# A change to a kernel

A Trainium2 kernel in Tile for eight cores. Each change is traced through the code before it is run; then its result is given, and at the end why.

## The inputs

From the reference program:

~~~python
kernel_name = 'mk_sandwich_d1_jaxref_r4_18d3f4'
~~~

The reference program's inputs, by name, type and shape, before any split over the cores:

~~~text
L0_attn_query: bfloat16 [8, 512, 256]
L0_attn_in_proj_w: bfloat16 [768, 256]
L0_attn_out_proj_w: bfloat16 [256, 256]
L0_ffn_Wq: bfloat16 [256, 256]
L0_ffn_Wk_c: bfloat16 [256, 64]
L0_ffn_Wv_c: bfloat16 [256, 64]
L0_ffn_Wk: bfloat16 [64, 256]
L0_ffn_Wv: bfloat16 [64, 256]
L0_ffn_Wo: bfloat16 [256, 256]
L0_ffn_W_shared_in: bfloat16 [256, 1024]
L0_ffn_W_shared_out: bfloat16 [512, 256]
L0_ffn_W1_shared: bfloat16 [256, 1024]
L0_ffn_W2_experts: bfloat16 [8, 512, 256]
L0_ffn_Wg_gate: bfloat16 [256, 2]
L0_ffn_We_gate: bfloat16 [256, 8]
L0_ffn_group_bias: bfloat16 [2]
L0_ffn_expert_bias: bfloat16 [8]
L0_ffn_norm1_w: bfloat16 [256]
L0_ffn_norm2_w: bfloat16 [256]
~~~

## The kernel

This version passes the check below. Parts that the changes do not touch are left out, as marked.

~~~python
import numpy as np
from concourse import mybir
import concourse.bass as bass
F32 = mybir.dt.float32
BF = mybir.dt.bfloat16
ACT = mybir.ActivationFunctionType
ALU = mybir.AluOpType
AX = mybir.AxisListType
T, D, H, DH, NB = 512, 256, 16, 16, 4
GROUPS = [list(range(8))]
OKLIM = 1024
PT = 5
def input_shard_spec():
    return {"L0_attn_query": (("core_a", "core_b", "hbm"), None, None)}
def _consts():
    p = np.arange(128)
    d = p % 16
    f = 10000.0 ** (-(2.0 * (d // 2)) / 16.0)
    ang = f[:, None] * np.arange(T)[None, :]
    cos = np.cos(ang)
    sin = np.sin(ang) * np.where(d % 2 == 0, 1.0, -1.0)[:, None]
    even = ((p % 32) < 16).astype(np.float64)
    perm = np.arange(128).reshape(2, 4, 16).transpose(1, 0, 2).ravel()
    small = np.concatenate([np.eye(128), np.eye(128)[:, perm], even[:, None], 1 - even[:, None]], 1)
    big = np.concatenate([cos, sin], 1)
    return small.astype(np.float32), big.astype(np.float32)
BIAS = dict(V=0.0, S=0.0, G=0.0)
PRIO = None
PICKS = {}
TANH = [(0, 2)]
class Sched:
    def __init__(self, pools, warm=None):
        self.t = dict.fromkeys(("PE", "S", "V", "G"), 0.0)
        self.pools = {k: dict(make=f, free=[0.0] * n, n=0) for k, (n, f) in pools.items()}
        self.ev, self.threads, self.warm, self.table = {}, [], warm, "exp"
        self.gone = 0
    def add(self, gen, prio, at=0.0):
        self.threads.append(dict(g=gen, prio=PRIO[len(self.threads) + self.gone] if PRIO else prio, at=at, req=None, new=True, k=0, n=len(self.threads) + self.gone))
    def _switch(self, r):
        return 1.3 if len(r) > 4 and r[4] != self.table else 0.0
    def _start(self, th):
        r = th["req"]
        if r[0] == "op":
            return max(th["at"], self.t[r[1]]) + self._switch(r)
        if r[0] == "wait":
            return None if r[1] not in self.ev else max(th["at"], self.ev[r[1]])
        at, off = th["at"], {}
        for k in r[1]:
            p = self.pools[k]
            f = p["free"][(p["n"] + off.get(k, 0)) % len(p["free"])]
            if f is None:
                return None
            off[k] = off.get(k, 0) + 1
            at = max(at, f)
        return at
    def _finish(self, at, path):
        for eng, dur in path:
            at = max(at, self.t[eng]) + dur + 0.08 + BIAS[eng]
        return at
    def _next(self, th, val=None):
        try:
            r = next(th["g"]) if th["new"] else th["g"].send(val)
            th["new"] = False
            while r[0] in ("set", "free", "pick"):
                val = None
                if r[0] == "set":
                    self.ev[r[1]] = th["at"]
                elif r[0] == "pick":
                    th["k"] += 1
                    val = PICKS.get((th["n"], th["k"]))
                    if val is None:
                        val = min(range(len(r[1])), key=lambda n: self._finish(th["at"], r[1][n]))
                else:
                    p = self.pools[r[1]]
                    p["free"][r[2][0]] = th["at"]
                r = th["g"].send(val)
            th["req"] = r
        except StopIteration:
            self.threads.remove(th)
            self.gone += 1
    def run(self, until=None):
        for th in list(self.threads):
            if th["req"] is None:
                self._next(th)
        while self.threads and (until is None or not all(u in self.ev for u in until)):
            done = False
            for th in list(self.threads):
                if th["req"][0] == "wait" and th["req"][1] in self.ev:
                    th["at"] = max(th["at"], self.ev[th["req"][1]])
                    self._next(th)
                    done = True
            if done:
                continue
            best = None
            for th in self.threads:
                st = self._start(th)
                if st is not None:
                    if th["req"][0] == "alloc":
                        st = max(st, self.t[th["req"][2]])
                    key = (st + 0.02 * th["prio"], th["n"])
                    if best is None or key < best[0]:
                        best = (key, th, st)
            assert best is not None, "deadlock: " + str([(th["n"], th["req"]) for th in self.threads])
            _, th, st = best
            r = th["req"]
            if r[0] == "alloc":
                got = []
                for k in r[1]:
                    p = self.pools[k]
                    slot = p["n"] % len(p["free"])
                    th["at"] = max(th["at"], p["free"][slot])
                    p["free"][slot] = None
                    p["n"] += 1
                    got.append((slot, p["make"]()))
                self._next(th, got)
                if th in self.threads and th["req"][0] == "op":
                    self._do(th)
            else:
                self._do(th)
    def _do(self, th):
        _, eng, dur = th["req"][:3]
        st = max(th["at"], self.t[eng])
        st += self._switch(th["req"])
        if len(th["req"]) > 4:
            self.table = th["req"][4]
        if eng == "PE" and self.warm and len(th["req"]) > 3:
            self.warm(th["req"][3], min(6, int((st - self.t[eng]) / 0.35)))
        self.t[eng] = st + dur
        th["at"] = st + dur + (0.2 if eng == "PE" else 0.08)
        self._next(th)
def drive(gen, pools):
    val = None
    try:
        r = next(gen)
        while True:
            val = [(0, pools[k][1]()) for k in r[1]] if r[0] == "alloc" else 0 if r[0] == "pick" else None
            r = gen.send(val)
    except StopIteration:
        pass
def kernel(tc, ins, outs):
    nc = tc.nc
    V, S, G, PE = nc.vector, nc.scalar, nc.gpsimd, nc.tensor
# ... lines 143 to 147 left out
    with (
        tc.tile_pool(name="w", bufs=1) as wp,
        tc.tile_pool(name="a", bufs=1) as ap,
        tc.tile_pool(name="r", bufs=2) as rp,
        tc.tile_pool(name="ps", bufs=3, space=bass.MemoryType.PSUM) as psS,
        tc.tile_pool(name="po", bufs=2, space=bass.MemoryType.PSUM) as psO,
    ):
        cache = {}
        def W(name, shape, dt=F32):
            if name not in cache:
                cache[name] = wp.tile(shape, dt, name=name)
            return cache[name]
        def psA(dt=F32, n=1024):
            return psS.tile([128, n], dt, name="s1", tag="s1")
        def psB(dt=F32, n=512):
            return psO.tile([128, n], dt, name="o1", tag="o1")
        wz = W("wz", [128, 512], BF)
        V.memset(wz[:], 0.0)
        def keep_warm(ps, n):
            for _ in range(n):
                PE.matmul(ps, lhsT=wz[:, 0:128], rhs=wz[:], start=True, stop=True)
# ... lines 169 to 180 left out
        nc.sync.dma_start(out=wo[:], in_=i["L0_attn_out_proj_w"][:, :].rearrange("(m p) d -> p m d", p=128))
        def wload(name, key, eng):
            src = i[key]
            kc = src.shape[0] // 128
            t = W(name, [128, kc, src.shape[1]], BF)
            eng.dma_start(out=t[:], in_=src[:, :].rearrange("(k p) n -> p k n", p=128))
            return t
# ... lines 188 to 214 left out
        n2 = W("n2", [128, D], BF)
# ... lines 216 to 227 left out
        def stats(src_ap, mv):
            st = rp.tile([128, 6], F32, name="st", bufs=4)
            V.bn_stats(st[:], src_ap)
            V.bn_aggr(mv, st[:])
        def headperm(dst, src, eng):
            o = dst.rearrange("p (c j a d) -> p a c j d", c=2, j=4, a=2)
            s_ = src.rearrange("p (c a j d) -> p a c j d", c=2, j=4, a=2)
            for a in range(2):
                eng.tensor_copy(o[:, a], s_[:, a])
# ... lines 237 to 254 left out
        def prep_wo():
            (h, ps), = yield ("alloc", "A", "PE")
            yield ("op", "PE", 0.4)
            for kc in range(2):
                for m in range(2):
                    PE.matmul(ps[:, kc * 256 + m * 128:kc * 256 + m * 128 + 128], lhsT=wo[:, m, kc * 128:kc * 128 + 128], rhs=idb,
                              start=(kc == 0 and m == 0), stop=(kc == 1 and m == 1), skip_group_check=True)
            yield ("op", "S", 0.48)
            S.activation(woT[:].rearrange("p k n -> p (k n)"), ps[:, 0:512], ACT.Copy)
            yield ("free", "A", (h,))
            yield ("set", "wo")
        def prep_wq():
            for kc in range(2):
                yield ("op", "G", 0.46)
                headperm(wqp[:, kc, :], wq[:, kc, :], G)
            yield ("op", "G", 0.46)
            headperm(wkp[:], wk[:], G)
            yield ("set", "wq")
        def prep_wg():
            yield ("op", "G", 0.28)
            G.tensor_copy(wg[:], wgb[:])
            G.tensor_copy(gbf[:], gb[:])
            yield ("set", "wg")
# ... lines 278 to 291 left out
        on = xn
# ... lines 293 to 300 left out
        yT = W("yT", [128, 2, T])
# ... lines 302 to 305 left out
        cmp = W("cmp", [128, NB, 64])
        cmp2 = W("cmp2", [128, NB, 64])
        lt = W("lt", [128, 64])
# ... lines 309 to 312 left out
        junk = wk
        yo = W("yo", [128, NB, D], BF)
        PASSES = ((0, 0), (1, 0), (0, 1))
        H0, H1, B2, B3 = (0, 2), (2, 2), (2, 1), (3, 1)
        cols = lambda R: slice(R[0] * 128, (R[0] + R[1]) * 128)
        tsl = lambda R: slice(R[0], R[0] + R[1])
        blocks = lambda R: range(R[0], R[0] + R[1])
        hs = lambda hb: slice(hb * 256, hb * 256 + 256)
        hp = lambda hb: (2 * hb, 2 * hb + 1)
        def view2(ps):
            return ps.rearrange("p (a n) -> p a n", a=2)
        def rms_stats(slot, a, R):
            for t in blocks(R):
                stats(a[:, t, :], mv[:, slot, t, :])
            m = mv[:, slot, tsl(R), :]
            V.tensor_mul(m[:, :, 0:1], m[:, :, 0:1], m[:, :, 0:1])
            V.tensor_add(m[:, :, 1:2], m[:, :, 1:2], m[:, :, 0:1])
        dve = lambda n: 0.07 + n / 960
        act = lambda n: 0.03 + n * 0.00094
        mmb = lambda n: n * 0.00052
        POW = 0.6
        def rstd(slot, var, R, eps):
            dst = rs[:, slot, tsl(R)]
            V.tensor_scalar(dst, var, eps, None, ALU.add)
            yield ("op", "G", POW)
            G.tensor_tensor(dst, dst, mh4[:, 0:R[1]], ALU.pow)
        pool_tt = lambda n: 0.12 + n * 0.00195
        def either(*opts):
            k = yield ("pick", [[o[0:2]] for o in opts])
            yield ("op", opts[k][0], opts[k][1])
            opts[k][2]()
        def flip_split(src_, hi, lo, R):
            (h, pst), = yield ("alloc", "B", "PE")
            yield ("op", "PE", mmb(2048 * R[1] // 2), pst)
            ps = pst[:, 0:256 * R[1]]
            for kc in range(2):
                for n, t in enumerate(blocks(R)):
                    b = (kc * R[1] + n) * 128
                    PE.transpose(ps[:, b:b + 128], src_[:, t, kc * 128:kc * 128 + 128], idf)
            yield ("op", "S", act(256 * R[1]))
            S.activation(hi[:, :, cols(R)], view2(ps), ACT.Copy)
            yield ("op", "V", dve(256 * R[1]))
            V.tensor_sub(lo[:, :, cols(R)], view2(ps), hi[:, :, cols(R)])
            yield ("free", "B", (h,))
        def qk_job(idx, mms, c, R):
            qk, kk = qks[idx], kks[idx]
            m = 128 * R[1]
            todo = sorted(((n, kq, w, v) for kq in range(2) for n, (w, v) in enumerate(mms(kq))), key=lambda z: z[0:2])
            last = {kq: max(z[0] for z in todo if z[1] == kq) for kq in range(2)}
            (ht, (t, r)), (h, pst) = yield ("alloc", "TB", "PE")
            yield ("op", "PE", mmb(m * len(todo)), pst)
            ps = pst[:, 0:2 * m]
            for i_, (n, kq, w, v) in enumerate(todo):
                PE.matmul(ps[:, kq * m:kq * m + m], lhsT=w, rhs=v, start=(i_ == 0), stop=(n == last[kq]), skip_group_check=True)
            yield ("op", "V", dve(4 * m))
            t4 = t[:, :, 0:2 * m].rearrange("p a (b n) -> p a b n", b=2)
            V.tensor_tensor(t4, view2(ps).unsqueeze(1).to_broadcast([128, 2, 2, m]),
                            rope[:, :, cols(R)].unsqueeze(2).to_broadcast([128, 2, 2, m]), ALU.mult)
            yield ("free", "B", (h,))
            yield ("op", "V", dve(2 * m) + 0.05)
            V.stream_shuffle(t[:, 1, 0:2 * m], t[:, 1, 0:2 * m], [p ^ 1 for p in range(32)])
            rr, ta, tb_ = r[:, 0:2 * m], t[:, 0, 0:2 * m], t[:, 1, 0:2 * m]
            yield from either(("V", dve(2 * m) + 0.05, lambda: V.tensor_add(rr, ta, tb_)),
                              ("G", pool_tt(2 * m), lambda: G.tensor_add(rr, ta, tb_)))
            r2 = view2(rr)
            hi, lo = qk[:, 0, c, :, cols(R)], qk[:, 1, c, :, cols(R)]
            yield from either(("V", dve(m), lambda: V.tensor_copy(hi, r2)), ("S", act(2 * m), lambda: S.activation(hi, r2, ACT.Copy)))
            yield from either(("V", dve(2 * m), lambda: V.tensor_sub(lo, r2, hi)), ("G", pool_tt(2 * m), lambda: G.tensor_sub(lo, r2, hi)))
            yield ("free", "T", (ht,))
            kr = qk[:, :, c, 0, cols(R)]
            for par, mask in ((0, mE), (1, mO)):
                dst = kk[:, c, par, :, cols(R)]
                yield from either(("V", dve(m * 0.75), lambda: V.tensor_scalar(dst, kr, mask, None, ALU.mult)),
                                  ("S", act(2 * m) + 0.1, lambda: S.activation(dst, kr, ACT.Copy, scale=mask)))
                yield ("set", ("kO" if par else "kE", idx, R, c))
        def proj_x(ps, w2c, R):
            n = 0
            for s_ in (xh, xl):
                for kc in range(2):
                    PE.matmul(ps, lhsT=w2c(kc), rhs=s_[:, kc, cols(R)], start=(n == 0), stop=(n == 3))
                    n += 1
        def proj_tok(pst, lhs, w, R):
            ps = pst[:, 0:256 * R[1]]
            for i_, t in enumerate(blocks(R)):
                n = 0
                for kc in range(2):
                    for s_ in lhs:
                        PE.matmul(ps[:, i_ * 256:i_ * 256 + 256], lhsT=s_[:, kc, t * 128:t * 128 + 128], rhs=w(kc),
                                  start=(n == 0), stop=(n == 2 * len(lhs) - 1))
                        n += 1
            return ps.rearrange("p (t n) -> p t n", n=256)
        def put_v(idx, ps, R):
            o_, a = vas[idx][:, tsl(R), :, 0:16], ps.rearrange("p t (h d) -> p t h d", h=H)
            n = 256 * R[1]
            yield from either(("S", act(n), lambda: S.activation(o_, a, ACT.Copy)), ("V", dve(n), lambda: V.tensor_copy(o_, a)))
        def ln1(R):
            yield ("op", "V", 0.6 * R[1] + 0.07)
            for t in blocks(R):
                stats(x[:, t, :], mv[:, 0, t, :])
            yield from rstd(0, mv[:, 0, tsl(R), 1], R, 1e-5)
            for t in blocks(R):
                yield ("op", "V", 0.33)
                V.tensor_scalar(xn[:, t, :], x[:, t, :], mv[:, 0, t, 0:1], rs[:, 0, t:t + 1], ALU.subtract, ALU.mult)
            yield from flip_split(xn, xh, xl, R)
            yield ("set", ("x1h", R))
        def x_mms(w2c, R):
            return [(w2c(kc), s_[:, kc, cols(R)]) for s_ in (xh, xl) for kc in range(2)]
        def q1(R, c):
            yield ("wait", ("x1h", R))
            yield ("wait", ("wqk", 0))
            yield ("wait", ("wqk", 1))
            yield from qk_job(0, lambda kq: x_mms(lambda kc: wT[:, kc, 1 - kq, c * 128:c * 128 + 128], R), c, R)
        def v1(R):
            yield ("wait", ("x1h", R))
            yield ("wait", ("wv", 0))
            yield ("wait", ("wv", 1))
            (h, pst), = yield ("alloc", "B", "PE")
            yield ("op", "PE", mmb(1024 * R[1]), pst)
            ps = proj_tok(pst, (xh, xl), lambda kc: wT[:, kc, 2, :], R)
            yield from put_v(0, ps, R)
            yield ("free", "B", (h,))
            yield ("set", ("v", 0, R))
# ... lines 435 to 449 left out
        def v2(R):
            m = 128 * R[1]
            yield ("wait", ("kv", R))
            (h, pst), = yield ("alloc", "B", "PE")
            yield ("op", "PE", mmb(2 * m), pst)
            ps = pst[:, 0:2 * m].rearrange("p (t n) -> p t n", n=256)
            for n, t in enumerate(blocks(R)):
                PE.matmul(ps[:, n, :], lhsT=kvs[:, 1, t * 128:t * 128 + 128], rhs=wv[:], start=True, stop=True)
            yield from put_v(1, ps, R)
            yield ("free", "B", (h,))
            yield ("set", ("v", 1, R))
        def q2(R, c):
            def mms(kq):
                if kq:
                    return x_mms(lambda kc: wqp[:, kc, c * 128:c * 128 + 128], R)
                return [(wkp[:, c * 128:c * 128 + 128], kvs[:, 0, cols(R)])]
            yield ("wait", ("kv", R))
            yield ("wait", "wq")
            yield from qk_job(1, mms, c, R)
        def tail(idx, cs, R):
            k, w = 8 * len(cs), 128 * len(cs)
            for g in range(2 * len(cs)):
                yield ("wait", ("o", idx, R if idx == 0 or R == H0 else H1, 2 * cs[0] + g))
            (h, pst), = yield ("alloc", "B", "PE")
            yield ("op", "PE", mmb(1024 * R[1] * len(cs)), pst)
# ... lines 475 to 487 left out
        def tails(idx, R):
            for cs in ([(0,), (1,)] if R[1] == 2 else [(0, 1)]):
                yield from tail(idx, cs, R)
            yield ("set", ("on", idx, R))
        def post1(R):
            yield from flip_split(on, oh, ol, R)
            yield ("wait", "wo")
            (h, pst), = yield ("alloc", "B", "PE")
            yield ("op", "PE", mmb(1024 * R[1]), pst)
# ... lines 497 to 504 left out
            for n, t in enumerate(blocks(R)):
                stats(x1[:, t, :], mv[:, 2, t, :])
            V.scalar_tensor_tensor(nm[:, tsl(R)], mv[:, 1, tsl(R), 0], -1.0, rs[:, 1, tsl(R)], ALU.mult, ALU.mult)
            yield ("free", "B", (h,))
            yield from rstd(2, mv[:, 2, tsl(R), 1], R, 1e-5)
            for t in blocks(R):
                yield ("op", "V", 0.33)
                V.tensor_scalar(src[:, t, :], x1[:, t, :], mv[:, 2, t, 0:1], rs[:, 2, t:t + 1], ALU.subtract, ALU.mult)
        def post2(R):
            yield from flip_split(on, oh, ol, R)
            (h, pst), = yield ("alloc", "B", "PE")
            yield ("op", "PE", mmb(1024 * R[1]), pst)
            a = proj_tok(pst, (oh, ol), lambda kc: wo2[:, kc, :], R)
            yield ("op", "V", dve(256 * R[1]))
            V.tensor_add(y[:, tsl(R), :], a, src[:, tsl(R), :])
            yield ("free", "B", (h,))
            yield ("op", "V", 0.6 * R[1] + 0.5)
            rms_stats(3, y, R)
            yield from rstd(3, mv[:, 3, tsl(R), 1], R, 1e-6)
            for t in blocks(R):
                yield ("op", "V", 0.35)
                V.scalar_tensor_tensor(y[:, t, :], y[:, t, :], rs[:, 3, t:t + 1], n1[:], ALU.mult, ALU.mult)
            (h, pst), = yield ("alloc", "B", "PE")
            yield ("op", "PE", mmb(1024 * R[1]), pst)
            ps = pst[:, 0:256 * R[1]]
            for kc in range(2):
                for n, t in enumerate(blocks(R)):
                    b = (kc * R[1] + n) * 128
                    PE.transpose(ps[:, b:b + 128], y[:, t, kc * 128:kc * 128 + 128], idf)
            yield ("op", "S", act(256 * R[1]))
            S.activation(yb[:, :, cols(R)], view2(ps), ACT.Copy)
            yield ("set", ("yb", R))
            yield ("op", "V", dve(256 * R[1]))
            V.tensor_copy(yT[:, :, cols(R)], view2(ps))
            yield ("free", "B", (h,))
            yield ("set", ("yT", R))
        def router(R):
            n2_ = R[1]
            yield ("wait", ("yT", R))
            yield ("wait", "wg")
            (h, rps), = yield ("alloc", "B", "PE")
            yield ("op", "PE", 0.3 * n2_)
            for n, t in enumerate(blocks(R)):
                for kc in range(2):
                    PE.matmul(rps[:, n * 16:n * 16 + 10], lhsT=yT[:, kc, t * 128:t * 128 + 128], rhs=wg[:, kc, :],
                              start=(n == 0 and kc == 0), stop=(n == n2_ - 1 and kc == 1), skip_group_check=True)
            l_ = lg[:, tsl(R), :]
            yield ("op", "V", 1.5)
            V.tensor_add(l_, rps[:, 0:16 * n2_].rearrange("p (t e) -> p t e", e=16)[:, :, 0:10], gbf[:].unsqueeze(1).to_broadcast([128, n2_, 10]))
            yield ("free", "B", (h,))
            pen, one, el, ex, rank, wr = (rt[:, k, tsl(R), :] for k in range(6))
            in0, mx, den, gd, gn = (one[:, :, k:k + 1] for k in range(5))
            V.tensor_tensor(in0, l_[:, :, 0:1], l_[:, :, 1:2], ALU.is_ge)
            V.tensor_scalar(pen[:, :, 0:4], in0.to_broadcast([128, n2_, 4]), 1e30, -1e30, ALU.mult, ALU.add)
            V.tensor_scalar(pen[:, :, 4:8], in0.to_broadcast([128, n2_, 4]), -1e30, None, ALU.mult)
            V.tensor_add(el, l_[:, :, 2:10], pen)
            V.tensor_reduce(mx, el, AX.X, ALU.max)
            V.tensor_sub(ex, el, mx.to_broadcast([128, n2_, 8]))
            V.tensor_sub(gd, l_[:, :, 0:1], l_[:, :, 1:2])
            V.scalar_tensor_tensor(gn, gd, -1.0, gd, ALU.mult, ALU.min)
            yield ("op", "S", 0.3, None, "exp")
            S.activation(ex, ex, ACT.Exp)
            S.activation(gn, gn, ACT.Exp)
            yield ("op", "V", 2.4)
            for t in blocks(R):
                e_ = rt[:, 2, t, :]
                a_i = e_.unsqueeze(2).to_broadcast([128, 8, 8])
                a_j = e_.unsqueeze(1).to_broadcast([128, 8, 8])
                V.tensor_tensor(cmp[:, t, :].rearrange("p (i j) -> p i j", j=8), a_j, a_i, ALU.is_gt)
                V.tensor_tensor(cmp2[:, t, :].rearrange("p (i j) -> p i j", j=8), a_j, a_i, ALU.is_equal)
            V.tensor_mul(cmp2[:, tsl(R), :], cmp2[:, tsl(R), :], lt[:].unsqueeze(1).to_broadcast([128, n2_, 64]))
            V.tensor_add(cmp[:, tsl(R), :], cmp[:, tsl(R), :], cmp2[:, tsl(R), :])
            V.tensor_reduce(rank, cmp[:, tsl(R), :].rearrange("p t (i j) -> p t i j", j=8), AX.X, ALU.add)
            V.tensor_reduce(den, ex, AX.X, ALU.add)
            V.scalar_tensor_tensor(den, gn, 1.0, den, ALU.add, ALU.mult)
            V.reciprocal(den, den)
            V.scalar_tensor_tensor(wr, rank, 2.0, ex, ALU.is_lt, ALU.mult)
            V.tensor_mul(wr, wr, den.to_broadcast([128, n2_, 8]))
            yield ("set", ("wr", R))
        def glu(R, which, m):
            w = (wsi, w1)[which]
            q = 128 * R[1]
            yield ("wait", ("yb", R))
            (hu, u), (h, ps) = yield ("alloc", "UA", "PE")
            yield ("op", "PE", mmb(8 * q))
            for half in range(2):
                for mm in range(2):
                    col = half * 512 + (m + mm) * 128
                    for kc in range(2):
                        PE.matmul(ps[:, half * 512 + mm * q:half * 512 + mm * q + q], lhsT=w[:, kc, col:col + 128],
                                  rhs=yb[:, kc, cols(R)], start=(kc == 0), stop=(kc == 1))
            a, b, u2 = ps[:, 0:2 * q], view2(ps[:, 512:512 + 2 * q]), u[:, 0:2 * q]
            dst = hT[:, which, m:m + 2, cols(R)]
            if R in TANH:
                yield ("op", "S", act(2 * q))
                S.activation(u2, a, ACT.Tanh, scale=0.5)
                yield ("op", "V", dve(2 * q) + 0.07)
                V.scalar_tensor_tensor(u2, u2, 1.0, a, ALU.add, ALU.mult)
                yield ("op", "V", dve(2 * q) + 0.07)
                V.scalar_tensor_tensor(dst, view2(u2), 0.5, b, ALU.mult, ALU.mult)
            else:
                yield ("op", "S", act(2 * q), None, "silu")
                S.activation(u2, a, ACT.Silu)
                yield ("op", "V", dve(2 * q))
                V.tensor_mul(dst, b, view2(u2))
            yield ("free", "A", (h,))
            yield ("free", "U", (hu,))
            yield ("set", ("h", R, which, m))
        def shared(R, t):
            yield ("wait", ("yT", R))
            for m in (0, 2):
                yield ("wait", ("h", R, 0, m))
            (he, e), (h, ps) = yield ("alloc", ("GE", "B"), "PE")
            yield ("op", "PE", mmb(1024))
            for k in range(4):
                PE.matmul(ps[:, 0:256], lhsT=hT[:, 0, k, t * 128:t * 128 + 128], rhs=wso[:, k, :], start=(k == 0), stop=(k == 3))
            yield ("op", "S", act(256))
            S.activation(e[:], ps[:, 0:256], ACT.Copy)
            yield ("free", "B", (h,))
            yield ("op", "G", 0.68)
            G.tensor_add(y[:, t, :], y[:, t, :], e[:])
            yield ("free", "GE", (he,))
            yield ("set", ("sh", t))
        def experts(R, t, e4):
            for m in (0, 2):
                yield ("wait", ("h", R, 1, m))
            yield ("wait", ("wr", R))
            (h, ps), = yield ("alloc", "A", "PE")
            yield ("op", "PE", mmb(4096))
# ... lines 634 to 638 left out
            if e4:
                yield ("wait", ("sh", t))
                yield ("wait", ("ex", t, 0))
            for n in range(4):
                k = 0 if e4 == 0 and n == 0 else (yield ("pick", [[("V", 0.4)], [("S", act(256) + 0.1), ("G", 0.68)]]))
                if k:
                    (he, e), = yield ("alloc", ("GE",), "S")
                    yield ("op", "S", act(256) + 0.1)
                    S.activation(e[:], ps[:, n * 256:n * 256 + 256], ACT.Copy, scale=wcol(n))
                    yield ("op", "G", 0.68)
                    G.tensor_add(y[:, t, :], y[:, t, :], e[:])
                    yield ("free", "GE", (he,))
                else:
                    yield ("op", "V", 0.4)
                    if e4 == 0 and n == 0:
                        V.tensor_scalar(acc[:, t, :], ps[:, n * 256:n * 256 + 256], wcol(n), None, ALU.mult)
                    else:
                        V.scalar_tensor_tensor(acc[:, t, :], ps[:, n * 256:n * 256 + 256], wcol(n), acc[:, t, :], ALU.mult, ALU.add)
            yield ("free", "A", (h,))
            yield ("set", ("ex", t, e4))
        def last(t):
            yield ("wait", ("sh", t))
            yield ("wait", ("ex", t, 0))
            yield ("wait", ("ex", t, 4))
            a = acc[:, t, :]
            (hz, z), = yield ("alloc", "Z", "V")
            yield ("op", "V", 0.35)
            V.tensor_add(a, a, y[:, t, :])
            m6, q = mv[:, 6, t, :], rs[:, 4, t:t + 1]
            yield ("op", "V", 0.97)
            V.tensor_mul(z[:], a, n2[:])
            stats(z[:], m6)
            yield ("op", "S", 0.45)
            S.activation(junk[:], a, ACT.Square, accum_out=q)
            yield ("op", "V", 0.2)
            V.tensor_scalar(q, q, 1e-5 / D, 1e-11, ALU.mult, ALU.add)
            V.tensor_add(q, q, m6[:, 1:2])
            yield ("op", "G", 0.5)
            G.tensor_tensor(q, q, mh4[:, 0:1], ALU.pow)
            yield ("op", "V", 0.75)
            V.tensor_scalar(z[:], z[:], m6[:, 0:1], q, ALU.subtract, ALU.mult)
            V.scalar_tensor_tensor(yo[:, t, :], z[:], nm[:, t:t + 1], x1[:, t, :], ALU.add, ALU.add)
            yield ("free", "Z", (hz,))
            yield ("set", ("yo", t))
        def segs1(R):
            if R == H0:
                return [(0, 0, 256, 0), (1, 128, 128, 256)]
            t = R[0]
            return [(t, t * 128, 128, 0), (t - 1, t * 128, 128, 128), (t - 2, t * 128, 121, 256)]
        def segs2(R, kp):
            return [(2 * kp, R[0] * 128, 256, 0), (2 * kp + 1, R[0] * 128, 256, 256)]
        def step(idx, g, R, segs, needs, v_needs, first=True, final=True):
            qk, kk, va = qks[idx], kks[idx], vas[idx]
            c, par = g // 2, g % 2
            n = segs[-1][3] + segs[-1][2]
            for r_ in needs:
                yield ("wait", ("kO" if par else "kE", idx, r_, c))
            (hp_, pt), (h0, s0), (h1, s1) = yield ("alloc", "PAA", "PE")
            yield ("op", "PE", mmb(3 * n) + 0.15)
            sts = (s0, s1)
            for kb, q0, m, off in segs:
                for pi, (a, b) in enumerate(PASSES):
                    for j in range(4):
                        r = slice(32 * j, 32 * j + 32)
                        PE.matmul(sts[j // 2][:, j % 2 * 512 + off:j % 2 * 512 + off + m], lhsT=kk[r, c, par, a, kb * 128:kb * 128 + 128],
                                  rhs=qk[r, b, c, 1, q0:q0 + m], start=(pi == 0), stop=(pi == 2))
            for j, hh in ((0, h0), (2, h1)):
                yield ("op", "S", act(2 * n), None, "exp")
                o_, a = pt[:, j:j + 2, 0:n], view2(sts[j // 2][:])[:, :, 0:n]
                if idx == 0:
                    S.activation(o_, a, ACT.Exp, scale=0.25)
                else:
                    S.activation(o_, a, ACT.Exp, scale=0.25, bias=shift)
                yield ("free", "A", (hh,))
            if idx == 0:
                for kb, q0, m, off in segs:
                    d0 = q0 - kb * 128
                    if d0 == 0:
                        yield ("op", "G", 0.58)
                        z = pt[:, :, off:off + 128]
                        G.affine_select(z, z, pattern=[[0, 4], [1, 128]], compare_op=ALU.is_ge, fill=0.0, base=0, channel_multiplier=-1)
                    c0 = max(0, 250 - d0)
                    if c0 < m:
                        yield ("op", "G", 0.07 + 0.004 * (m - c0))
                        z = pt[:, :, off + c0:off + m]
                        G.affine_select(z, z, pattern=[[0, 4], [-1, m - c0]], compare_op=ALU.is_ge, fill=0.0,
                                        base=249 - d0 - c0, channel_multiplier=1)
            for r_ in v_needs:
                yield ("wait", ("v", idx, r_))
            if not first:
                yield ("wait", ("o1", idx, R, g))
            (ho, o), = yield ("alloc", "B", "PE")
            yield ("op", "PE", mmb(4 * n))
            for si, (kb, q0, m, off) in enumerate(segs):
                for j in range(4):
                    c0 = q0 - R[0] * 128
                    PE.matmul(o[32 * j:32 * j + 32, c0:c0 + m], lhsT=va[:, kb, 4 * g + j, :], rhs=pt[:, j, off:off + m],
                              start=(si == 0), stop=(si == len(segs) - 1), skip_group_check=True)
            yield ("free", "P", (hp_,))
            dst = osb[:, g, cols(R)]
            if first:
                yield from either(("V", dve(128 * R[1]), lambda: V.tensor_copy(dst, o[:, 0:128 * R[1]])),
                                  ("S", act(128 * R[1]), lambda: S.activation(dst, o[:, 0:128 * R[1]], ACT.Copy)))
            else:
                yield ("op", "V", dve(128 * R[1]))
                V.tensor_add(dst, o[:, 0:128 * R[1]], dst)
            yield ("free", "B", (ho,))
            yield ("set", ("o" if final else "o1", idx, R, g))
        def attention_safe(idx, band):
            qk, kk, va = qks[idx], kks[idx], vas[idx]
            for g in range(4):
                c, par = g // 2, g % 2
                for j in range(4):
                    r = slice(32 * j, 32 * j + 32)
                    h = 4 * g + j
                    for tb in range(NB):
# ... lines 755 to 758 left out
                        p = rp.tile([128, 4, T], F32, name="pt", bufs=PT)
# ... lines 760 to 765 left out
                        mx = rp.tile([128, 1], F32, name="mx")
# ... lines 767 to 776 left out
                        rc = rp.tile([128, 1], F32, name="rc")
                        V.reciprocal(rc[:], o[:, 16:17])
                        V.tensor_scalar(on[:, tb, h * 16:h * 16 + 16], o[:, 0:16], rc[:], None, ALU.mult)
        def ffn_threads(R):
            ts = [glu(R, w, m) for w in range(2) for m in (0, 2)] + [router(R)]
            for t in blocks(R):
                ts += [shared(R, t), experts(R, t, 0), experts(R, t, 4), last(t)]
            return ts
        pools = {
            "A": (3, psA), "B": (2, psB),
            "P": (PT, lambda: rp.tile([128, 4, T], F32, name="pt", bufs=PT)),
            "T": (2, lambda: (rp.tile([128, 2, 512], F32, name="t"), rp.tile([128, 512], F32, name="r"))),
            "U": (2, lambda: rp.tile([128, 512], F32, name="u")),
            "GE": (3, lambda: rp.tile([128, D], F32, name="ge", bufs=3)),
            "Z": (2, lambda: rp.tile([128, D], F32, name="z")),
        }
        def front_safe():
            seq = lambda *gs: [drive(g, pools) for g in gs]
            for R in (H0, H1):
                seq(ln1(R), q1(R, 0), v1(R), q1(R, 1))
            attention_safe(0, True)
            for R in (H0, H1):
                seq(post1(R), kv2(R), q2(R, 0), v2(R), q2(R, 1))
            attention_safe(1, False)
            for R in (H0, H1):
                seq(post2(R))
                seq(*ffn_threads(R))
        def chain(*gens):
            for g in gens:
                yield from g
        def sender(t):
            yield ("wait", ("yo", t))
            yield ("op", "G", 0.2)
            send(t)
        def front():
            S.activation(idbp[:], sm[:, 0:256], ACT.Copy)
            keep_warm(psB()[:], 8)
            sc = Sched(pools, keep_warm)
            sc.t.update(PE=4.0, S=3.5, V=3.3, G=3.3)
            sc.pools["B"]["n"] = 1
            sc.add(ln1(H0), 0, 3.3)
            for kc in range(2):
                sc.add(prep_in(kc), 2, 4.4)
            sc.add(ln1(H1), 30, 3.3)
            sc.add(q1(H0, 0), 1)
            sc.add(v1(H0), 3)
            sc.add(q1(H0, 1), 8)
            sc.add(q1(H1, 0), 12)
            sc.add(v1(H1), 13)
            sc.add(q1(H1, 1), 14)
            sc.add(prep_wo(), 50, 14)
            sc.add(prep_wq(), 50, 16)
            sc.add(prep_wg(), 60, 25)
            for g in range(4):
                sc.add(step(0, g, H0, segs1(H0), [H0], [H0]), 10 + g)
            for k, R in enumerate((B2, B3)):
                for g in range(4):
                    sc.add(step(0, g, R, segs1(R), [H0, H1], [H0, H1]), 20 + 4 * k + g)
            KEYS = [[H0], [B2, B3]]
            for R, pr in ((H0, 8), (B2, 12), (B3, 10)):
                sc.add(chain(tails(0, R), post1(R), kv2(R)), pr)
                sc.add(q2(R, 0), pr + 1)
                sc.add(v2(R), pr + 2)
                sc.add(q2(R, 1), pr + 3)
            for g in range(4):
                sc.add(step(1, g, H0, segs2(H0, 0), [H0], [H0], True, False), 40 + g)
                sc.add(step(1, g, H0, segs2(H0, 1), [H0, B2, B3], [B2, B3], False, True), 44 + g)
            for g in range(4):
                sc.add(step(1, g, H1, segs2(H1, 0), [H0, B2, B3], [H0], True, False), 50 + 2 * g)
                sc.add(step(1, g, H1, segs2(H1, 1), [H0, B2, B3], [B2, B3], False, True), 51 + 2 * g)
            for R, pr in ((H0, 45), (B2, 40), (B3, 42)):
                sc.add(chain(tails(1, R), post2(R)), pr)
            for R, pr in ((H0, 60), (B2, 70), (B3, 80)):
                for n, th in enumerate(ffn_threads(R)):
                    sc.add(th, pr + (0 if n < 5 else n - 4))
            sc.run([("on", 1, B2), ("on", 1, B3)])
            with open_link() as link[0]:
                check_sums()
                for t in range(NB):
                    sc.add(sender(t), 0)
                sc.run()
        def check_sums():
            rlf = rl[:].rearrange("p a t k -> p (a t k)")
            okt = W("okt", [128, 128])
            V.tensor_scalar(okt[:], rlf, 1e-30, None, ALU.is_ge)
            V.scalar_tensor_tensor(okt[:], rlf, 1e25, okt[:], ALU.is_le, ALU.mult)
            okc = W("okc", [128, 1])
            V.tensor_reduce(okc[:], okt[:], AX.X, ALU.min)
            cc = link[0]
            recv = cc.sems[NB]
            inc = cc.remote_dma_broadcast_einops(oka[:], okc[:], remote_sem=recv, repeat="R p f -> S p R f")
            cc.wait_inc(recv, inc, acquire=[oka[:]])
        link = [None]
        def open_link():
            return tc.collective(replica_groups=GROUPS, shared_outs=[oka[:], ek[:]], sems=NB + 1)
        def send(t):
            cc = link[0]
            recv = cc.sems[t]
            inc = cc.remote_dma_broadcast_einops(every[:, t], yo[:, t, :], remote_sem=recv, repeat="R p f -> S p R f")
            cc.wait_inc(recv, inc, acquire=[every[:, t]])
            nc.sync.dma_start(out=out[:, t * 128:t * 128 + 128, :].rearrange("r p d -> p r d"), in_=every[:, t])
        every = ek[:].rearrange("p (t r d) -> p t r d", t=NB, r=8)
        oka = W("oka", [128, 8, 1])
        with tc.manual_schedule(engines={mybir.EngineType.PE, mybir.EngineType.DVE, mybir.EngineType.Activation, mybir.EngineType.Pool}):
# ... lines 881 to 885 left out
            fl = psB()
            PE.matmul(fl[0:1, 0:1], lhsT=okr[:], rhs=ones[:], start=True, stop=True)
            oki = W("oki", [1, 1], mybir.dt.int32)
            V.tensor_copy(oki[:], fl[0:1, 0:1])
# ... lines 890 to 897 left out
~~~

## The check

Each version is built for the chip and then run in the instruction-level simulator with its race detector on. The run must end, and the outputs must be finite and agree with the reference within bounds. A version can fail by a data race, a semaphore race, a deadlock, NaN or inf, wrong values, a read of memory that it has not written, or a refusal by the build. The simulator fills memory that was never written with NaN and refuses most reads of bytes that still belong to an earlier tile. Tile gives a tile its slot at its first write; tiles of one tag take their slots in the order in which the code first writes them, while other ready work may be reordered; a deadlock over slots is found when the kernel is built. The race detector takes semaphore waits and drains, with what follows from them, as order. Queue order serves between TensorE's matmuls and transposes, except in the row-tile case below; on another engine it does not order a compute instruction's write after an earlier compute instruction's read, whatever the distance. It also counts as data races, when nothing orders them, two engines on one PSUM bank and 32-partition quadrant, reads included; two matmuls from different row tiles of one tiling mode into one bank and quadrant; and two Pool instructions in which different Q7 cores both read or both write the same 16 partitions, the cores being counted from each operand's start partition. A wait on an engine's compute instruction covers its earlier compute instructions. Most reads of SBUF or PSUM bytes last written under another tensor's name are refused, padding included.

## Change 1, to the kernel above

~~~diff
--- before.py
+++ after.py
@@ -24,27 +24,29 @@
     small = np.concatenate([np.eye(128), np.eye(128)[:, perm], even[:, None], 1 - even[:, None]], 1)
     big = np.concatenate([cos, sin], 1)
     return small.astype(np.float32), big.astype(np.float32)
-BIAS = dict(V=0.0, S=0.0, G=0.0)
+BIAS = dict(V=0.49, S=0.4, G=0.72)
 PRIO = None
 PICKS = {}
-TANH = [(0, 2)]
+TANH = []
+LATENCY = dict(PE=0.2, S=0.13, V=0.13, G=0.09)
 class Sched:
     def __init__(self, pools, warm=None):
         self.t = dict.fromkeys(("PE", "S", "V", "G"), 0.0)
         self.pools = {k: dict(make=f, free=[0.0] * n, n=0) for k, (n, f) in pools.items()}
         self.ev, self.threads, self.warm, self.table = {}, [], warm, "exp"
-        self.gone = 0
+        self.gone, self.ready, self.parked = 0, [], {}
     def add(self, gen, prio, at=0.0):
-        self.threads.append(dict(g=gen, prio=PRIO[len(self.threads) + self.gone] if PRIO else prio, at=at, req=None, new=True, k=0, n=len(self.threads) + self.gone))
+        self.threads.append(dict(g=gen, prio=PRIO[len(self.threads) + self.gone] if PRIO else prio, at=at, req=None, new=True, k=0, last=None, n=len(self.threads) + self.gone))
     def _switch(self, r):
         return 1.3 if len(r) > 4 and r[4] != self.table else 0.0
+    def _at(self, th, eng=None):
+        last = th["last"]
+        return th["at"] + (0.0 if last is None else 0.1 if last == eng else LATENCY[last])
     def _start(self, th):
         r = th["req"]
         if r[0] == "op":
-            return max(th["at"], self.t[r[1]]) + self._switch(r)
-        if r[0] == "wait":
-            return None if r[1] not in self.ev else max(th["at"], self.ev[r[1]])
-        at, off = th["at"], {}
+            return max(self._at(th, r[1]), self.t[r[1]]) + self._switch(r)
+        at, off = self._at(th, r[2]), {}
         for k in r[1]:
             p = self.pools[k]
             f = p["free"][(p["n"] + off.get(k, 0)) % len(p["free"])]
@@ -57,42 +59,50 @@
         for eng, dur in path:
             at = max(at, self.t[eng]) + dur + 0.08 + BIAS[eng]
         return at
+    def _wake(self, th, event):
+        if self.ev[event] > th["at"]:
+            th["at"], th["last"] = self.ev[event], None
     def _next(self, th, val=None):
+        woken = []
+        if th in self.ready:
+            self.ready.remove(th)
         try:
             r = next(th["g"]) if th["new"] else th["g"].send(val)
             th["new"] = False
-            while r[0] in ("set", "free", "pick"):
+            while r[0] in ("set", "free", "pick") or r[0] == "wait" and r[1] in self.ev:
                 val = None
                 if r[0] == "set":
-                    self.ev[r[1]] = th["at"]
+                    self.ev[r[1]] = self._at(th)
+                    woken += self.parked.pop(r[1], [])
+                elif r[0] == "wait":
+                    self._wake(th, r[1])
                 elif r[0] == "pick":
                     th["k"] += 1
                     val = PICKS.get((th["n"], th["k"]))
                     if val is None:
-                        val = min(range(len(r[1])), key=lambda n: self._finish(th["at"], r[1][n]))
+                        val = min(range(len(r[1])), key=lambda n: self._finish(self._at(th), r[1][n]))
                 else:
                     p = self.pools[r[1]]
-                    p["free"][r[2][0]] = th["at"]
+                    p["free"][r[2][0]] = self._at(th)
                 r = th["g"].send(val)
             th["req"] = r
+            if r[0] == "wait":
+                self.parked.setdefault(r[1], []).append(th)
+            else:
+                self.ready.append(th)
         except StopIteration:
             self.threads.remove(th)
             self.gone += 1
+        for w in woken:
+            self._wake(w, w["req"][1])
+            self._next(w)
     def run(self, until=None):
         for th in list(self.threads):
             if th["req"] is None:
                 self._next(th)
         while self.threads and (until is None or not all(u in self.ev for u in until)):
-            done = False
-            for th in list(self.threads):
-                if th["req"][0] == "wait" and th["req"][1] in self.ev:
-                    th["at"] = max(th["at"], self.ev[th["req"][1]])
-                    self._next(th)
-                    done = True
-            if done:
-                continue
             best = None
-            for th in self.threads:
+            for th in self.ready:
                 st = self._start(th)
                 if st is not None:
                     if th["req"][0] == "alloc":
@@ -108,25 +118,26 @@
                 for k in r[1]:
                     p = self.pools[k]
                     slot = p["n"] % len(p["free"])
-                    th["at"] = max(th["at"], p["free"][slot])
+                    if p["free"][slot] > th["at"]:
+                        th["at"], th["last"] = p["free"][slot], None
                     p["free"][slot] = None
                     p["n"] += 1
                     got.append((slot, p["make"]()))
                 self._next(th, got)
-                if th in self.threads and th["req"][0] == "op":
+                if th in self.ready and th["req"][0] == "op":
                     self._do(th)
             else:
                 self._do(th)
     def _do(self, th):
         _, eng, dur = th["req"][:3]
-        st = max(th["at"], self.t[eng])
+        st = max(self._at(th, eng), self.t[eng])
         st += self._switch(th["req"])
         if len(th["req"]) > 4:
             self.table = th["req"][4]
         if eng == "PE" and self.warm and len(th["req"]) > 3:
             self.warm(th["req"][3], min(6, int((st - self.t[eng]) / 0.35)))
         self.t[eng] = st + dur
-        th["at"] = st + dur + (0.2 if eng == "PE" else 0.08)
+        th["at"], th["last"] = st + dur, eng
         self._next(th)
 def drive(gen, pools):
     val = None
@@ -349,8 +360,9 @@
                 for n, t in enumerate(blocks(R)):
                     b = (kc * R[1] + n) * 128
                     PE.transpose(ps[:, b:b + 128], src_[:, t, kc * 128:kc * 128 + 128], idf)
-            yield ("op", "S", act(256 * R[1]))
-            S.activation(hi[:, :, cols(R)], view2(ps), ACT.Copy)
+            n = 256 * R[1]
+            yield from either(("S", act(n), lambda: S.activation(hi[:, :, cols(R)], view2(ps), ACT.Copy)),
+                              ("V", dve(n), lambda: V.tensor_copy(hi[:, :, cols(R)], view2(ps))))
             yield ("op", "V", dve(256 * R[1]))
             V.tensor_sub(lo[:, :, cols(R)], view2(ps), hi[:, :, cols(R)])
             yield ("free", "B", (h,))
@@ -369,10 +381,10 @@
             V.tensor_tensor(t4, view2(ps).unsqueeze(1).to_broadcast([128, 2, 2, m]),
                             rope[:, :, cols(R)].unsqueeze(2).to_broadcast([128, 2, 2, m]), ALU.mult)
             yield ("free", "B", (h,))
-            yield ("op", "V", dve(2 * m) + 0.05)
+            yield ("op", "V", dve(2 * m))
             V.stream_shuffle(t[:, 1, 0:2 * m], t[:, 1, 0:2 * m], [p ^ 1 for p in range(32)])
             rr, ta, tb_ = r[:, 0:2 * m], t[:, 0, 0:2 * m], t[:, 1, 0:2 * m]
-            yield from either(("V", dve(2 * m) + 0.05, lambda: V.tensor_add(rr, ta, tb_)),
+            yield from either(("V", dve(2 * m), lambda: V.tensor_add(rr, ta, tb_)),
                               ("G", pool_tt(2 * m), lambda: G.tensor_add(rr, ta, tb_)))
             r2 = view2(rr)
             hi, lo = qk[:, 0, c, :, cols(R)], qk[:, 1, c, :, cols(R)]
@@ -534,8 +546,9 @@
             yield ("op", "S", act(256 * R[1]))
             S.activation(yb[:, :, cols(R)], view2(ps), ACT.Copy)
             yield ("set", ("yb", R))
-            yield ("op", "V", dve(256 * R[1]))
-            V.tensor_copy(yT[:, :, cols(R)], view2(ps))
+            n = 256 * R[1]
+            yield from either(("V", dve(n), lambda: V.tensor_copy(yT[:, :, cols(R)], view2(ps))),
+                              ("S", act(n), lambda: S.activation(yT[:, :, cols(R)], view2(ps), ACT.Copy)))
             yield ("free", "B", (h,))
             yield ("set", ("yT", R))
         def router(R):
@@ -565,15 +578,17 @@
             yield ("op", "S", 0.3, None, "exp")
             S.activation(ex, ex, ACT.Exp)
             S.activation(gn, gn, ACT.Exp)
-            yield ("op", "V", 2.4)
             for t in blocks(R):
                 e_ = rt[:, 2, t, :]
                 a_i = e_.unsqueeze(2).to_broadcast([128, 8, 8])
                 a_j = e_.unsqueeze(1).to_broadcast([128, 8, 8])
-                V.tensor_tensor(cmp[:, t, :].rearrange("p (i j) -> p i j", j=8), a_j, a_i, ALU.is_gt)
-                V.tensor_tensor(cmp2[:, t, :].rearrange("p (i j) -> p i j", j=8), a_j, a_i, ALU.is_equal)
-            V.tensor_mul(cmp2[:, tsl(R), :], cmp2[:, tsl(R), :], lt[:].unsqueeze(1).to_broadcast([128, n2_, 64]))
-            V.tensor_add(cmp[:, tsl(R), :], cmp[:, tsl(R), :], cmp2[:, tsl(R), :])
+                yield ("op", "G", 0.5)
+                G.tensor_tensor(cmp[:, t, :].rearrange("p (i j) -> p i j", j=8), a_j, a_i, ALU.is_gt)
+                G.tensor_tensor(cmp2[:, t, :].rearrange("p (i j) -> p i j", j=8), a_j, a_i, ALU.is_equal)
+            yield ("op", "G", 0.76)
+            G.tensor_mul(cmp2[:, tsl(R), :], cmp2[:, tsl(R), :], lt[:].unsqueeze(1).to_broadcast([128, n2_, 64]))
+            G.tensor_add(cmp[:, tsl(R), :], cmp[:, tsl(R), :], cmp2[:, tsl(R), :])
+            yield ("op", "V", 0.9)
             V.tensor_reduce(rank, cmp[:, tsl(R), :].rearrange("p t (i j) -> p t i j", j=8), AX.X, ALU.add)
             V.tensor_reduce(den, ex, AX.X, ALU.add)
             V.scalar_tensor_tensor(den, gn, 1.0, den, ALU.add, ALU.mult)
@@ -649,7 +664,7 @@
                     G.tensor_add(y[:, t, :], y[:, t, :], e[:])
                     yield ("free", "GE", (he,))
                 else:
-                    yield ("op", "V", 0.4)
+                    yield ("op", "V", 0.31)
                     if e4 == 0 and n == 0:
                         V.tensor_scalar(acc[:, t, :], ps[:, n * 256:n * 256 + 256], wcol(n), None, ALU.mult)
                     else:
@@ -662,20 +677,19 @@
             yield ("wait", ("ex", t, 4))
             a = acc[:, t, :]
             (hz, z), = yield ("alloc", "Z", "V")
-            yield ("op", "V", 0.35)
-            V.tensor_add(a, a, y[:, t, :])
+            yield from either(("V", 0.34, lambda: V.tensor_add(a, a, y[:, t, :])), ("G", 0.68, lambda: G.tensor_add(a, a, y[:, t, :])))
             m6, q = mv[:, 6, t, :], rs[:, 4, t:t + 1]
-            yield ("op", "V", 0.97)
-            V.tensor_mul(z[:], a, n2[:])
+            yield ("op", "S", 0.36)
+            S.activation(junk[:], a, ACT.Square, accum_out=q)
+            yield from either(("V", 0.4, lambda: V.tensor_mul(z[:], a, n2[:])), ("G", 0.68, lambda: G.tensor_mul(z[:], a, n2[:])))
+            yield ("op", "V", 0.6)
             stats(z[:], m6)
-            yield ("op", "S", 0.45)
-            S.activation(junk[:], a, ACT.Square, accum_out=q)
             yield ("op", "V", 0.2)
             V.tensor_scalar(q, q, 1e-5 / D, 1e-11, ALU.mult, ALU.add)
             V.tensor_add(q, q, m6[:, 1:2])
             yield ("op", "G", 0.5)
             G.tensor_tensor(q, q, mh4[:, 0:1], ALU.pow)
-            yield ("op", "V", 0.75)
+            yield ("op", "V", 0.7)
             V.tensor_scalar(z[:], z[:], m6[:, 0:1], q, ALU.subtract, ALU.mult)
             V.scalar_tensor_tensor(yo[:, t, :], z[:], nm[:, t:t + 1], x1[:, t, :], ALU.add, ALU.add)
             yield ("free", "Z", (hz,))
@@ -844,12 +858,12 @@
             for g in range(4):
                 sc.add(step(1, g, H1, segs2(H1, 0), [H0, B2, B3], [H0], True, False), 50 + 2 * g)
                 sc.add(step(1, g, H1, segs2(H1, 1), [H0, B2, B3], [B2, B3], False, True), 51 + 2 * g)
-            for R, pr in ((H0, 45), (B2, 40), (B3, 42)):
+            for R, pr in ((H0, 45), (H1, 40)):
                 sc.add(chain(tails(1, R), post2(R)), pr)
-            for R, pr in ((H0, 60), (B2, 70), (B3, 80)):
+            for R, pr in ((H0, 60), (H1, 70)):
                 for n, th in enumerate(ffn_threads(R)):
                     sc.add(th, pr + (0 if n < 5 else n - 4))
-            sc.run([("on", 1, B2), ("on", 1, B3)])
+            sc.run([("on", 1, H1)])
             with open_link() as link[0]:
                 check_sums()
                 for t in range(NB):
~~~

### Trace

**Step 1. The hunks, in order.**
- Constants: `BIAS` gets nonzero values, `TANH` becomes empty, and `LATENCY` is new.
- `Sched`: adds `ready`, `parked` and `last`. Waits are now satisfied inside `_next`, and `_at` adds latency by engine.
- `flip_split`: the `hi` copy out of a B tile may run on S or V.
- `qk_job`: two duration numbers change.
- `post2`: the `yT` copy may run on V or S.
- `router`: the writes of `cmp`/`cmp2` move from V to G, with a G request per block.
- `experts`: a duration.
- `last`: the add into `acc` and the product into `z` may go to V or G, and Square moves before the product.
- `front`: the second tail, `post2` and FFN of blocks 2 and 3 run as one `H1` thread set, and `until` becomes `("on", 1, H1)`.

**Step 2. Can the new wake logic lose a thread?** A thread whose request is a wait on an unset event goes to `self.parked.setdefault(r[1], []).append(th)`, and any other request to `self.ready`. When the event is set, `woken += self.parked.pop(r[1], [])` collects it, and after the try block `_next(w)` resumes it. The setter is itself already stored, parked or removed by then, so no generator is re-entered. A wait on an event already set is consumed in the loop. On StopIteration the thread has already left `ready` at the top. `th in self.ready` compares dicts, but identity matches first, and two different threads differ at the first key, `g`, so tile operands in `req` are not compared. In the second `run()`, only the four senders have `req` None. No thread is lost.

**Step 3. Indices in the scheduler.** `_at(th, r[2])` needs a third field on an alloc. The printed allocs have it, for example `("alloc", ("GE",), "S")` and `("alloc", "Z", "V")`, and the old `run` already read `th["req"][2]`. `LATENCY` has all four engine keys. In `_do`, `last` is set to `eng`, one of the four. `_wake` and the slot branch set `last` to None, which `_at` handles.

**Step 4. Can the slot model run dry?** The dangerous hold is `experts(R, t, 4)`, which takes an A slot and then waits for `("sh", t)` and `("ex", t, 0)`. There are 3 A slots. `ex(t,0)` waits on the same `h` and `wr` events, so both wake at the same `at`; priorities pr+2 against pr+3 put `ex(t,0)` first. Its remaining needs are engines and GE, whose holders only need S and G. `("sh", t)` needs `glu` with which=0; those two threads have the same wait as which=1, equal priority and lower `n`, so they take A before the which=1 pair that `experts` waits for. With H1: t=2 gives pr 72 and 73, t=3 gives 76 and 77; the order inside each pair holds. The `step` pairs for H1 have 50+2g against 51+2g with equal needs, so a final step holding P waits for a first step that was allocated earlier. No cycle is found.

**Step 5. Does merging B2 and B3 into H1 break an event name?** `tails(1, H1)` runs `tail` with cs (0,), then (1,). The wait is `R if idx == 0 or R == H0 else H1`, giving `("o", 1, H1, 0..3)`, which the final H1 steps set. Then `("on", 1, H1)` is set, matching `until`. `post2(H1)` sets `("yb", H1)` and `("yT", H1)`; `glu`, `router` and `shared` wait on these with the same R. `src[:, 2:4]` and `nm[:, 2:4]` come from `post1(B2)` and `post1(B3)`; these precede `kv2`, `q2` and thus `kE`/`kO` for idx 1, which every H1 step requires. So the writes come earlier in the code. The same argument puts `post1`'s reads of `oh`/`ol` ahead of the new overwrites.

**Step 6. Shapes at R = (2, 2).** B tiles hold 512 fp32 columns; `256*R[1]` = 512, exactly one bank. In `glu`, q = 256: half 0 covers 0..511, half 1 512..1023, each matmul within one bank. `u` has 512 columns and 2q = 512. `router` uses n*16+10 = 26 columns at most. `mh4[:, 0:2]` is the width H0 uses. Everything fits.

**Step 7. Does `check_sums` read rows of `rl` not yet written?** The tail body is partly left out, so who writes `rl` cannot be read there. If tails do, the H0 tail must come before `("on", 1, H1)`. Its steps have priorities 40 to 47 against 50 to 57 for H1, and tail H0 at 45 beats the H1 steps when start times tie. The H1 set event needs the last H1 step plus two tails. H0 finishing first is expected but not enforced, as it was not under the former `until` either.

**Step 8. `flip_split` and `yT` picks.** The lambdas run inside `either`, so `n` and R are current. V or S may read PSUM. `tensor_sub` on V then reads `ps` and `hi`: one PSUM input and one SBUF input. Tile tracks these accesses and serialises same-bank pairs of different engines.

**Step 9. `router` on G.** `e_` is `rt[:, 2]`, that is `el`, written by V before; `cmp`, `cmp2` and `lt` are W tiles with SBUF as the default space, so GpSimd may touch them. Nothing is read from PSUM. All operands start at partition 0, so each Q7 core keeps its own 16 partitions. G writes `cmp2`, multiplies in place, adds into `cmp`; V reduces after that in code order, so Tile supplies the wait. `ex` is written by S before V reduces `den`. The Trainium skill does not list `is_gt` for GpSimd by name, but it describes elementwise `tensor_tensor` there as software, and `pow` and `is_ge` already run on it. The values are 0/1 and unchanged.

**Step 10. `last`.** Add on V or G: `acc` and `y` are SBUF, and `ex(t,4)` and `sh` precede it. Square on S reads `a` after the add, writes `q` through `accum_out`, and V uses `q` only later. The product into `z` reads `a` and bf16 `n2`; `stats` reads `z` after it. Could z tiles be first written in another order than allocated? With t=1 written before t=0, at most two are live in code order, since a third alloc needs its model slot freed. Slots come from a free pool, so two suffice.

**Step 11. Silu for H0.** `V.tensor_mul(dst, b, view2(u2))` has one PSUM input. This is the branch B2 and B3 used; x·sigmoid(x) equals the old tanh form, so values agree.

**Step 12. Weighing.** No certain fault was found. The riskiest new access is the H1 tail and `post2` over data produced by two threads, closed by the `[H0, B2, B3]` needs of the H1 steps. Residual doubt lies in the partly unseen `tail` with `rl`, and in comparisons on GpSimd. The forecast is a pass.

Verdict before the run: it passes the check (chance of passing: 82 in 100).

### Result

The version was refused by the build.

~~~text
AssertionError: tensor_tensor on nc.gpsimd: is_gt with in0 dt.float32, in1 dt.float32 and out dt.float32 has no Pool-engine datapath: with a floating-point out the Pool engine runs only pow, or add, subtract and mult on floating-point inputs (neuron-cc: NCC_IBIR766 "the Pool engine only supports pow/add/subtract/mult for float TensorTensor", or NCC_IXCG966 / NCC_IXCG083 when in0 is a 32- or 64-bit integer); use nc.vector.tensor_tensor
~~~

## Trying a fix

The build refuses a tensor_tensor on nc.gpsimd: is_gt with in0, in1 and out all float32. With a floating-point out, the Pool engine's tensor_tensor runs only pow, or add, subtract and mult on floating-point inputs. The change brings this about in router, where cmp[:, t, :] is now written by G.tensor_tensor with ALU.is_gt. Its neighbour into cmp2 with ALU.is_equal has the same fault and would be refused next. Step 9 accepted both because affine_select uses is_ge, but that is another instruction. The comparisons need an engine that has them for float32, and the message names nc.vector. Returning just these two to V keeps the tensor_mul and tensor_add on G, which are mult and add. The other printed G arithmetic, in last included, is add, subtract, mult or pow.

~~~diff
--- before.py
+++ after.py
@@ -583,7 +583,7 @@
                 a_i = e_.unsqueeze(2).to_broadcast([128, 8, 8])
                 a_j = e_.unsqueeze(1).to_broadcast([128, 8, 8])
-                yield ("op", "G", 0.5)
-                G.tensor_tensor(cmp[:, t, :].rearrange("p (i j) -> p i j", j=8), a_j, a_i, ALU.is_gt)
-                G.tensor_tensor(cmp2[:, t, :].rearrange("p (i j) -> p i j", j=8), a_j, a_i, ALU.is_equal)
+                yield ("op", "V", 0.3)
+                V.tensor_tensor(cmp[:, t, :].rearrange("p (i j) -> p i j", j=8), a_j, a_i, ALU.is_gt)
+                V.tensor_tensor(cmp2[:, t, :].rearrange("p (i j) -> p i j", j=8), a_j, a_i, ALU.is_equal)
             yield ("op", "G", 0.76)
             G.tensor_mul(cmp2[:, tsl(R), :], cmp2[:, tsl(R), :], lt[:].unsqueeze(1).to_broadcast([128, n2_, 64]))
~~~

Both comparisons return to the engine that ran them before the change, with the same operands, so the refusal closes. V now writes cmp and cmp2, G multiplies and adds, and V reduces; Tile supplies the waits across the engines, and no tile or slot is added. What remains is whatever the refusal hid: the new order of the threads, the merged H1 work, and rl read by check_sums. None shows a definite fault, so a pass is likely. Chance of passing: 80 in 100.

The patched version passed the check.

The run confirms that the build takes the patched version and that the check finds nothing more; it was not run on a chip. The patch cures the fault and adds no order beyond what the data needs. It gives up only the move of the two comparisons to G. That `is_equal` alone would be refused rests on the message's rule. Step 9 says "`pow` and `is_ge` already run on it" and does not name `affine_select`; that link is an inference.

## Why change 1 failed

The rule that decides the case is the build's own: the Pool engine's `tensor_tensor` has a short list of operations once the output is floating-point. `cmp` and `cmp2` are made by `W(...)` with its default dtype F32, so both comparisons fall under it. Before the change they ran on V, and the printed `tensor_tensor` calls on G used only `ALU.pow`, beside its adds and subtractions.

On a chip. The build refuses this version, so no program exists and nothing reaches a chip.

The trace in hindsight. Step 9 went wrong. It reached the exact lines and asked whether GpSimd may run `is_gt`, then closed the question with "`pow` and `is_ge` already run on it". The `pow` is a real Pool `tensor_tensor`: `G.tensor_tensor(dst, dst, mh4[:, 0:R[1]], ALU.pow)`. The only printed `is_ge` on G is the `compare_op=ALU.is_ge` of `G.affine_select`; the `tensor_tensor` with `ALU.is_ge` is `V.tensor_tensor(in0, ...)`. The remark that elementwise `tensor_tensor` there is software was also stretched to mean any ALU operation.

Listing the passing kernel's printed two-tensor arithmetic on G would have left only add, subtract and pow, with every tensor comparison on V: no precedent for the change. Step 12 kept comparisons on GpSimd as residual doubt but ranked the H1 merge as riskier. The patched version keeps that merge and passed.

To carry over. When a change puts a `tensor_tensor` with a floating-point output on Pool, check that its ALU operation is pow, or is add, subtract or mult on floating-point inputs. A compare inside `affine_select` is no precedent for it.
